# Start-up initialisation of the stacked query and key buffers: which engine clears and fills the constant rows, and the set-up semaphore counts

A Trainium2 kernel in raw Bass, reviewed for correctness before it was run.

## The reference

~~~python
import numpy as np
import jax
import jax.numpy as jnp
def _softmax(x, axis=-1):
    return jax.nn.softmax(x, axis=axis)
def _gelu(x):
    return jax.nn.gelu(x, approximate=True)
def _silu(x):
    return jax.nn.silu(x)
def _sigmoid(x):
    return jax.nn.sigmoid(x)
def _layernorm(x, axis=-1, eps=1e-05):
    m = jnp.mean(x, axis=axis, keepdims=True)
    v = jnp.var(x, axis=axis, keepdims=True)
    return (x - m) / jnp.sqrt(v + eps)
def _scatter_add(tgt, idx, src, axis=0):
    return tgt.at[idx].add(src)
def _segment_sum(src, seg, n):
    return jax.ops.segment_sum(src, seg, n)
kernel_name = 'mk_xattn_seq_d2_seqx_r8_058e45'
def setup_inputs(seed: int=0):
    np.random.seed(seed)
    _w = jnp.asarray
    def _rec_inputs():
        import jax
        import jax.numpy as jnp
        _rk = jax.random.key(seed)
        x = -0.0002928 + 1 * jax.random.normal(jax.random.fold_in(_rk, 1), (8, 256, 128), jnp.float32)
        _lenS = 256 - jax.random.randint(jax.random.fold_in(_rk, 7), (8,), 0, max(1, 256 // 4) + 1, jnp.int32)
        _lenS2 = 512 - jax.random.randint(jax.random.fold_in(_rk, 8), (8,), 0, max(1, 512 // 4) + 1, jnp.int32)
        _ctx_1024P = jax.random.normal(jax.random.fold_in(_rk, 11), (8, 16, 128), jnp.float32)
        _ctx_1024c = jax.random.dirichlet(jax.random.fold_in(_rk, 511), 0.3 * jnp.ones((16,), jnp.float32), (8, 512))
        _ctx_1024t = jnp.einsum('bsk,bkd->bsd', _ctx_1024c, _ctx_1024P)
        _ctx_1024t = _ctx_1024t * jax.lax.rsqrt(jnp.mean(jnp.square(_ctx_1024t)) + 1e-12) * 0.953939
        ctx_1024 = -1.39393e-06 + 0.999914 * (_ctx_1024t + 0.3 * jax.random.normal(jax.random.fold_in(_rk, 611), (8, 512, 128), jnp.float32))
        _validS = jnp.arange(256)[None, :] < _lenS[:, None]
        _validS2 = jnp.arange(512)[None, :] < _lenS2[:, None]
        _causal = jnp.tril(jnp.ones((256, 256), dtype=bool))
        mask_BxS2_bf1 = jnp.ones((8, 512), dtype=bool)
        return (x, ctx_1024, mask_BxS2_bf1)
    x, ctx_1024, mask_BxS2_bf1 = _rec_inputs()
    def _L0_xattn_setup():
        import jax, jax.numpy as jnp
        import numpy as np
        B, L, M, D, H, FF, W = (2, 256, 256, 128, 16, 512, 64)
        DH = D // H
        def _layernorm(x, g, b, eps=1e-05):
            mu = x.mean(-1, keepdims=True)
            var = ((x - mu) ** 2).mean(-1, keepdims=True)
            return (x - mu) / jnp.sqrt(var + eps) * g + b
        def _mha(qx, kx, wq, bq, wk, bk, wv, bv, wo, bo, mask, bias):
            Bq, Lq, _ = qx.shape
            Lk = kx.shape[1]
            q = (qx @ wq + bq).reshape(Bq, Lq, H, DH).transpose(0, 2, 1, 3)
            k = (kx @ wk + bk).reshape(Bq, Lk, H, DH).transpose(0, 2, 1, 3)
            v = (kx @ wv + bv).reshape(Bq, Lk, H, DH).transpose(0, 2, 1, 3)
            s = jnp.einsum('bhqd,bhkd->bhqk', q, k) / jnp.sqrt(jnp.asarray(DH, qx.dtype))
            if bias is not None:
                s = s + bias[None]
            if mask is not None:
                s = jnp.where(mask[None, None], s, jnp.asarray(-1000000000.0, qx.dtype))
            a = jax.nn.softmax(s, axis=-1)
            o = jnp.einsum('bhqk,bhkd->bhqd', a, v).transpose(0, 2, 1, 3).reshape(Bq, Lq, D)
            return o @ wo + bo
        def _forward(x, mem, swq, sbq, swk, sbk, swv, sbv, swo, sbo, cwq, cbq, cwk, cbk, cwv, cbv, cwo, cbo, w1, b1, w2, b2, g1, be1, g2, be2, g3, be3):
            i = jnp.arange(L)[:, None]
            j = jnp.arange(L)[None, :]
            mask = (j <= i) & (i - j < W)
            slopes = 2.0 ** (-8.0 * jnp.arange(1, H + 1, dtype=x.dtype) / H)
            bias = slopes[:, None, None] * (j - i).astype(x.dtype)[None]
            sa = _mha(x, x, swq, sbq, swk, sbk, swv, sbv, swo, sbo, mask, bias)
            x = _layernorm(x + sa, g1, be1)
            ca = _mha(x, mem, cwq, cbq, cwk, cbk, cwv, cbv, cwo, cbo, None, None)
            x = _layernorm(x + ca, g2, be2)
            ff = jax.nn.gelu(x @ w1 + b1, approximate=False) @ w2 + b2
            return _layernorm(x + ff, g3, be3)
        key = jax.random.key(seed)
        ks = jax.random.split(key, 16)
        s = 0.02
        inp = {'x': jax.random.normal(ks[0], (B, L, D), jnp.float32), 'mem': jax.random.normal(ks[1], (B, M, D), jnp.float32)}
        for n, k in zip(['swq', 'swk', 'swv', 'swo'], jax.random.split(ks[2], 4)):
            inp[n] = jax.random.normal(k, (D, D), jnp.float32) * s
        for n in ['sbq', 'sbk', 'sbv', 'sbo']:
            inp[n] = jnp.zeros((D,), jnp.float32)
        for n, k in zip(['cwq', 'cwk', 'cwv', 'cwo'], jax.random.split(ks[3], 4)):
            inp[n] = jax.random.normal(k, (D, D), jnp.float32) * s
        for n in ['cbq', 'cbk', 'cbv', 'cbo']:
            inp[n] = jnp.zeros((D,), jnp.float32)
        inp['w1'] = jax.random.normal(ks[4], (D, FF), jnp.float32) * s
        inp['b1'] = jnp.zeros((FF,), jnp.float32)
        inp['w2'] = jax.random.normal(ks[5], (FF, D), jnp.float32) * s
        inp['b2'] = jnp.zeros((D,), jnp.float32)
        for n in ['g1', 'g2', 'g3']:
            inp[n] = jnp.ones((D,), jnp.float32)
        for n in ['be1', 'be2', 'be3']:
            inp[n] = jnp.zeros((D,), jnp.float32)
        return inp
    _L0_xattn_all = _L0_xattn_setup()
    _L0_xattn_in = {k: v for k, v in _L0_xattn_all.items() if k in ('swq', 'sbq', 'swk', 'sbk', 'swv', 'sbv', 'swo', 'sbo', 'cwq', 'cbq', 'cwk', 'cbk', 'cwv', 'cbv', 'cwo', 'cbo', 'w1', 'b1', 'w2', 'b2', 'g1', 'be1', 'g2', 'be2', 'g3', 'be3')}
    del _L0_xattn_all
    def _L1_xattn_setup():
        import jax, jax.numpy as jnp
        import numpy as np
        EPS = 1e-06
        N_HEADS = 16
        def rmsnorm(x, g):
            return x * jax.lax.rsqrt(jnp.mean(x * x, axis=-1, keepdims=True) + EPS) * g
        key = jax.random.key(seed)
        ks = jax.random.split(key, 8)
        B, Tq, Tc, dq, dc, dm = (2, 256, 256, 128, 128, 128)
        query = jax.random.normal(ks[0], (B, Tq, dq), dtype=jnp.float32)
        context = jax.random.normal(ks[1], (B, Tc, dc), dtype=jnp.float32)
        context_mask = jnp.ones((B, Tc), dtype=bool)
        s = 0.02
        Wq = jax.random.normal(ks[2], (dq, dm), dtype=jnp.float32) * s
        Wk = jax.random.normal(ks[3], (dc, dm), dtype=jnp.float32) * s
        Wv = jax.random.normal(ks[4], (dc, dm), dtype=jnp.float32) * s
        Wo = jax.random.normal(ks[5], (dm, dq), dtype=jnp.float32) * s
        g_q = jnp.ones((dq,), dtype=jnp.float32)
        g_c = jnp.ones((dc,), dtype=jnp.float32)
        g_out = jnp.ones((dq,), dtype=jnp.float32)
        return dict(query=query, context=context, context_mask=context_mask, Wq=Wq, Wk=Wk, Wv=Wv, Wo=Wo, g_q=g_q, g_c=g_c, g_out=g_out)
    _L1_xattn_all = _L1_xattn_setup()
    _L1_xattn_in = {k: v for k, v in _L1_xattn_all.items() if k in ('Wq', 'Wk', 'Wv', 'Wo', 'g_q', 'g_c', 'g_out')}
    del _L1_xattn_all
    return {'x': x, 'ctx_1024': ctx_1024, 'mask_BxS2_bf1': mask_BxS2_bf1, 'L0_xattn_swq': _L0_xattn_in['swq'], 'L0_xattn_sbq': _L0_xattn_in['sbq'], 'L0_xattn_swk': _L0_xattn_in['swk'], 'L0_xattn_sbk': _L0_xattn_in['sbk'], 'L0_xattn_swv': _L0_xattn_in['swv'], 'L0_xattn_sbv': _L0_xattn_in['sbv'], 'L0_xattn_swo': _L0_xattn_in['swo'], 'L0_xattn_sbo': _L0_xattn_in['sbo'], 'L0_xattn_cwq': _L0_xattn_in['cwq'], 'L0_xattn_cbq': _L0_xattn_in['cbq'], 'L0_xattn_cwk': _L0_xattn_in['cwk'], 'L0_xattn_cbk': _L0_xattn_in['cbk'], 'L0_xattn_cwv': _L0_xattn_in['cwv'], 'L0_xattn_cbv': _L0_xattn_in['cbv'], 'L0_xattn_cwo': _L0_xattn_in['cwo'], 'L0_xattn_cbo': _L0_xattn_in['cbo'], 'L0_xattn_w1': _L0_xattn_in['w1'], 'L0_xattn_b1': _L0_xattn_in['b1'], 'L0_xattn_w2': _L0_xattn_in['w2'], 'L0_xattn_b2': _L0_xattn_in['b2'], 'L0_xattn_g1': _L0_xattn_in['g1'], 'L0_xattn_be1': _L0_xattn_in['be1'], 'L0_xattn_g2': _L0_xattn_in['g2'], 'L0_xattn_be2': _L0_xattn_in['be2'], 'L0_xattn_g3': _L0_xattn_in['g3'], 'L0_xattn_be3': _L0_xattn_in['be3'], 'L1_xattn_Wq': _L1_xattn_in['Wq'], 'L1_xattn_Wk': _L1_xattn_in['Wk'], 'L1_xattn_Wv': _L1_xattn_in['Wv'], 'L1_xattn_Wo': _L1_xattn_in['Wo'], 'L1_xattn_g_q': _L1_xattn_in['g_q'], 'L1_xattn_g_c': _L1_xattn_in['g_c'], 'L1_xattn_g_out': _L1_xattn_in['g_out']}
def reference(x, ctx_1024, mask_BxS2_bf1, L0_xattn_swq, L0_xattn_sbq, L0_xattn_swk, L0_xattn_sbk, L0_xattn_swv, L0_xattn_sbv, L0_xattn_swo, L0_xattn_sbo, L0_xattn_cwq, L0_xattn_cbq, L0_xattn_cwk, L0_xattn_cbk, L0_xattn_cwv, L0_xattn_cbv, L0_xattn_cwo, L0_xattn_cbo, L0_xattn_w1, L0_xattn_b1, L0_xattn_w2, L0_xattn_b2, L0_xattn_g1, L0_xattn_be1, L0_xattn_g2, L0_xattn_be2, L0_xattn_g3, L0_xattn_be3, L1_xattn_Wq, L1_xattn_Wk, L1_xattn_Wv, L1_xattn_Wo, L1_xattn_g_q, L1_xattn_g_c, L1_xattn_g_out):
    import jax
    import jax.numpy as jnp
    def _L0_xattn_ref(x, mem, swq, sbq, swk, sbk, swv, sbv, swo, sbo, cwq, cbq, cwk, cbk, cwv, cbv, cwo, cbo, w1, b1, w2, b2, g1, be1, g2, be2, g3, be3):
        import jax, jax.numpy as jnp
        import numpy as np
        B, L, M, D, H, FF, W = (2, 256, 256, 128, 16, 512, 64)
        DH = D // H
        def _layernorm(x, g, b, eps=1e-05):
            mu = x.mean(-1, keepdims=True)
            var = ((x - mu) ** 2).mean(-1, keepdims=True)
            return (x - mu) / jnp.sqrt(var + eps) * g + b
        def _mha(qx, kx, wq, bq, wk, bk, wv, bv, wo, bo, mask, bias):
            Bq, Lq, _ = qx.shape
            Lk = kx.shape[1]
            q = (qx @ wq + bq).reshape(Bq, Lq, H, DH).transpose(0, 2, 1, 3)
            k = (kx @ wk + bk).reshape(Bq, Lk, H, DH).transpose(0, 2, 1, 3)
            v = (kx @ wv + bv).reshape(Bq, Lk, H, DH).transpose(0, 2, 1, 3)
            s = jnp.einsum('bhqd,bhkd->bhqk', q, k) / jnp.sqrt(jnp.asarray(DH, qx.dtype))
            if bias is not None:
                s = s + bias[None]
            if mask is not None:
                s = jnp.where(mask[None, None], s, jnp.asarray(-1000000000.0, qx.dtype))
            a = jax.nn.softmax(s, axis=-1)
            o = jnp.einsum('bhqk,bhkd->bhqd', a, v).transpose(0, 2, 1, 3).reshape(Bq, Lq, D)
            return o @ wo + bo
        def _forward(x, mem, swq, sbq, swk, sbk, swv, sbv, swo, sbo, cwq, cbq, cwk, cbk, cwv, cbv, cwo, cbo, w1, b1, w2, b2, g1, be1, g2, be2, g3, be3):
            i = jnp.arange(L)[:, None]
            j = jnp.arange(L)[None, :]
            mask = (j <= i) & (i - j < W)
            slopes = 2.0 ** (-8.0 * jnp.arange(1, H + 1, dtype=x.dtype) / H)
            bias = slopes[:, None, None] * (j - i).astype(x.dtype)[None]
            sa = _mha(x, x, swq, sbq, swk, sbk, swv, sbv, swo, sbo, mask, bias)
            x = _layernorm(x + sa, g1, be1)
            ca = _mha(x, mem, cwq, cbq, cwk, cbk, cwv, cbv, cwo, cbo, None, None)
            x = _layernorm(x + ca, g2, be2)
            ff = jax.nn.gelu(x @ w1 + b1, approximate=False) @ w2 + b2
            return _layernorm(x + ff, g3, be3)
        return _forward(x, mem, swq, sbq, swk, sbk, swv, sbv, swo, sbo, cwq, cbq, cwk, cbk, cwv, cbv, cwo, cbo, w1, b1, w2, b2, g1, be1, g2, be2, g3, be3)
    def _L1_xattn_ref(query, context, context_mask, Wq, Wk, Wv, Wo, g_q, g_c, g_out):
        import jax, jax.numpy as jnp
        import numpy as np
        EPS = 1e-06
        N_HEADS = 16
        def rmsnorm(x, g):
            return x * jax.lax.rsqrt(jnp.mean(x * x, axis=-1, keepdims=True) + EPS) * g
        B, Tq, _ = query.shape
        Tc = context.shape[1]
        H = N_HEADS
        dm = Wq.shape[1]
        hd = dm // H
        scale = hd ** (-0.5)
        q_norm = rmsnorm(query, g_q)
        c_norm = rmsnorm(context, g_c)
        Q = (q_norm @ Wq).reshape(B, Tq, H, hd).transpose(0, 2, 1, 3)
        K = (c_norm @ Wk).reshape(B, Tc, H, hd).transpose(0, 2, 1, 3)
        V = (c_norm @ Wv).reshape(B, Tc, H, hd).transpose(0, 2, 1, 3)
        scores = jnp.einsum('bhqd,bhkd->bhqk', Q, K) * scale
        scores = jnp.where(context_mask[:, None, None, :], scores, -jnp.inf)
        attn = jax.nn.softmax(scores, axis=-1)
        attn = jnp.nan_to_num(attn, nan=0.0)
        out = jnp.einsum('bhqk,bhkd->bhqd', attn, V)
        out = out.transpose(0, 2, 1, 3).reshape(B, Tq, dm)
        out = out @ Wo
        return rmsnorm(query + out, g_out)
    x = _L0_xattn_ref(x, ctx_1024, L0_xattn_swq, L0_xattn_sbq, L0_xattn_swk, L0_xattn_sbk, L0_xattn_swv, L0_xattn_sbv, L0_xattn_swo, L0_xattn_sbo, L0_xattn_cwq, L0_xattn_cbq, L0_xattn_cwk, L0_xattn_cbk, L0_xattn_cwv, L0_xattn_cbv, L0_xattn_cwo, L0_xattn_cbo, L0_xattn_w1, L0_xattn_b1, L0_xattn_w2, L0_xattn_b2, L0_xattn_g1, L0_xattn_be1, L0_xattn_g2, L0_xattn_be2, L0_xattn_g3, L0_xattn_be3)
    x = _L1_xattn_ref(x, ctx_1024, mask_BxS2_bf1, L1_xattn_Wq, L1_xattn_Wk, L1_xattn_Wv, L1_xattn_Wo, L1_xattn_g_q, L1_xattn_g_c, L1_xattn_g_out)
    return x
_drawn_inputs = setup_inputs
def setup_inputs(seed=0):
    import zlib
    import numpy as np
    out = dict(_drawn_inputs(seed))
    spreads = {'L0_xattn_sbq': (0.0, 0.8),
     'L0_xattn_sbk': (0.0, 2.0),
     'L0_xattn_sbv': (0.0, 0.37),
     'L0_xattn_sbo': (0.0, 0.1),
     'L0_xattn_cbq': (0.0, 2.0),
     'L0_xattn_cbk': (0.0, 2.0),
     'L0_xattn_cbv': (0.0, 0.396),
     'L0_xattn_cbo': (0.0, 0.1),
     'L0_xattn_b1': (0.0, 0.402),
     'L0_xattn_b2': (0.0, 0.1),
     'L0_xattn_g1': (1.0, 0.2),
     'L0_xattn_be1': (0.0, 0.1),
     'L0_xattn_g2': (1.0, 0.2),
     'L0_xattn_be2': (0.0, 0.1),
     'L0_xattn_g3': (1.0, 0.2),
     'L0_xattn_be3': (0.0, 0.1),
     'L1_xattn_g_q': (1.0, 0.6),
     'L1_xattn_g_c': (1.0, 0.6),
     'L1_xattn_g_out': (1.0, 0.2)}
    factors = {'L0_xattn_swq': 8.0,
     'L0_xattn_swk': 8.0,
     'L0_xattn_swv': 3.82,
     'L0_xattn_cwq': 8.0,
     'L0_xattn_cwk': 8.0,
     'L1_xattn_Wq': 8.0,
     'L1_xattn_Wk': 8.0}
    for name, (base, spread) in spreads.items():
        noise = np.random.default_rng([zlib.crc32(name.encode()), seed]).standard_normal(out[name].shape)
        drawn = base * np.exp(spread * noise) if base else spread * noise
        out[name] = jnp.asarray(drawn.astype(out[name].dtype))
    for name, factor in factors.items():
        out[name] = (out[name] * factor).astype(out[name].dtype)
    return out
~~~

## The kernel before

This version passed the check below.

Parts that the change does not touch are left out, as marked.

~~~python
from contextlib import ExitStack
import numpy as np
import concourse.bass as bass
from concourse import mybir
ALU = mybir.AluOpType
ACT = mybir.ActivationFunctionType
AX = mybir.AxisListType
F32 = mybir.dt.float32
BF16 = mybir.dt.bfloat16
U8 = mybir.dt.uint8
B, LQ, LK, D, H, FF, WIN = 8, 256, 512, 128, 16, 512, 64
DH = D // H
P = 128
QT = LQ // P
CT_N = LK // P
BLK = WIN
NBLK = LQ // BLK
PAD = BLK
SCALE = float(DH) ** -0.5
NEG = -1.0e30
CAP = 1.0e20
TINY = 1.0e-30
LN_EPS, RMS_EPS = 1e-5, 1e-6
PAIRS = (3, 2, 1)
NG = sum(PAIRS)
ROW_X = DH * NG
ROWS_MAX = 96
ROW_M = 96
ROWS_ALL = ROW_M + 3
QUADS = H // 4
KEYS = (LQ, LK, LK)
TILES = (QUADS, H, H)
MAXT = (QT * QUADS, QT * H, QT * H)
PV_LAG = 5
# ... lines 35 to 70 left out
SLOTS = (self_slots(), cross_slots(CROSS_1, 9), cross_slots(CROSS_2, 13), cross_slots(CROSS_12, 9))
# ... lines 72 to 86 left out
ONE = PerUnit(1)
TWO = PerUnit(2)
SCORES = PerUnit(*TILES)
MAXIMA = PerUnit(*MAXT)
QUAD4 = PerUnit(QUADS)
THREE = PerUnit(3)
FIVE = PerUnit(5)
STACKS = PerUnit(32, 32, 48)
DMA1 = PerUnit(16)
STORES = PerUnit(16 * 6)
FFN = PerUnit(0, 1, 0)
# ... lines 98 to 120 left out
def two_layer_kernel(nc, a, out):
    with ExitStack() as ctx:
        def sb(name, shape, dt=F32):
            return ctx.enter_context(nc.sbuf_tensor(name, shape, dt))
        def sem(name):
            return ctx.enter_context(nc.semaphore(name))
        st = ctx.enter_context(nc.psum_tensor("st", [P, 2, 1024], F32))
        mx = ctx.enter_context(nc.psum_tensor("mx", [P, 2, 512], F32))
        pv = ctx.enter_context(nc.psum_tensor("pv", [P, 512], F32))
        misc = ctx.enter_context(nc.psum_tensor("misc", [P, 512], F32))
        misc_bf = misc[:, :].bitcast(BF16)
        kst = [sb(f"kst{i}", [P, H, LK], BF16) for i in range(2)]
        qst = [sb(f"qst{i}", [P, H, LQ], BF16) for i in range(2)]
        probs = sb("probs", [P, QUADS, 4 * 1024])
        vp = [sb(f"vp{i}", [P, 4, H, 32]) for i in range(2)]
# ... lines 136 to 139 left out
        xT = [sb(f"xT{i}", [P, PAD + LQ]) for i in range(2)]
        cT = [sb(f"cT{i}", [P, LK]) for i in range(2)]
        qf, kf = sb("qf", [P, LQ]), sb("kf", [P, LK])
        qr, kr = sb("qr", [P, LQ]), sb("kr", [P, LK])
        qs, ks = sb("qs", [P, 3, LQ], BF16), sb("ks", [P, 3, LK], BF16)
        negmax = sb("negmax", [P, QT, H])
        mcap = [sb(f"mcap{i}", [P, QT, H // 2]) for i in range(2)]
# ... lines 147 to 188 left out
        bet = [rows[:, 7 + i, :] for i in range(3)]
        kmu = sb("kmu", [B, LK], U8)
        kmask = sb("kmask", [B, LK], BF16)
        qd = nc.dram_tensor("q_parts", [P, NG, LQ], BF16).ap()
        kd = nc.dram_tensor("k_parts", [P, NG, LK], BF16).ap()
        kmd = nc.dram_tensor("key_mask_rows", [B, LK], BF16).ap()
# ... lines 195 to 197 left out
        x_loaded = sem("x_loaded")
        stack_consts = sem("stack_consts")
        mask_loaded, mask_made, mask_stored = sem("mask_loaded"), sem("mask_made"), sem("mask_stored")
        dve_set, pool_set = sem("dve_set"), sem("pool_set")
        weights_made = sem("weights_made")
        bias_product = sem("bias_product")
        bias_made = sem("bias_made")
        ctx_loaded = [sem("ctx_loaded0"), sem("ctx_loaded1")]
        x_copied = sem("x_copied")
        squares_summed = sem("squares_summed")
        means_made = sem("means_made")
        inputs_normed = sem("inputs_normed")
        names = ("V", "XT", "CT", "D", "Q", "K", "A", "O", "M0", "M1", "X2", "F")
        ready = {n: sem("ready_" + n) for n in names}
        taken = {n: sem("taken_" + n) for n in names}
        q_steps, k_steps = sem("q_steps"), sem("k_steps")
        parts_stored = sem("parts_stored")
        stacks_loaded = [sem("stacks_loaded0"), sem("stacks_loaded1")]
        zeros_loaded = [[sem(f"zeros_loaded{i}_{half}") for half in range(2)]
                        for i in range(2)]
        m_steps = [sem("m_steps0"), sem("m_steps1")]
        mrows_loaded = [sem("mrows_loaded0"), sem("mrows_loaded1")]
        scores_ready, exp_done = sem("scores_ready"), sem("exp_done")
        pv_done = sem("pv_done")
        maxin_ready, max_done = sem("maxin_ready"), sem("max_done")
        raw_ready = sem("raw_ready")
        den_steps = sem("den_steps")
        xb_ready = sem("xb_ready")
        x_ready = sem("x_ready")
        x2_steps = sem("x2_steps")
        hidden_ready, gelu_done = sem("hidden_ready"), sem("gelu_done")
        out_stored = sem("out_stored")
        waits_passed = sem("waits_passed")
        COUNT = {n: ONE for n in names}
        COUNT["CT"] = PerUnit(0, 1, 1)
        COUNT["X2"] = COUNT["F"] = FFN
        CREDIT = {n: int(n == "F") for n in names}
        DVE_SETS, POOL_SETS = 10, 6
        CTX_LOADS = PerUnit(0, 8, 8)
        SQUARES = PerUnit(0, 0, QT + CT_N)
        HALVES = ((0, H // 2), (H // 2, H))
        def alone(eng):
            eng.sem_inc(waits_passed, 1)
        def ctx_value(u):
            if isinstance(u.batch, int):
                return CTX_LOADS.at(u, 0) - 8 * u.parity + 16
            return CTX_LOADS.at(u, 16 - 8 * u.parity)
        def has(name, u):
            if u is None or (name == "CT" and u.stage == 0):
                return False
            return name not in ("X2", "F") or u.stage == 1
        def units(u, before, nxt, nxt2):
            return {"V": nxt, "M0": nxt, "M1": u if in_flight(u)[0] else None, "XT": nxt2, "CT": nxt2, "Q": nxt2, "K": nxt2,
                    "D": before, "A": before, "O": before, "X2": before, "F": before}
        block = ctx.enter_context(nc.Block())
        def const_loads():
            yield ident[:, :], a["c_ident"]
            yield win[:, :, :], a["w_in"]
            yield cols[:, :], a["columns"]
            yield wo[:, :, :], a["w_out"]
            yield identb[:, :], a["c_identb"]
            yield mask_t[:, :], a["c_mask_t"]
            yield mask_q[:, :, :], a["c_mask_q"]
            yield pick[:, :], a["c_pick"]
            yield rows[:, :, :], a["vectors"].rearrange("(o v) d -> o v d", o=1).to_broadcast([P, 10, D])
            yield w1[:, :], a["L0_xattn_w1"]
            yield w2[:, :, :], a["L0_xattn_w2"].rearrange("(f p) d -> p f d", p=P)
        CONSTS = 16 * len(list(const_loads()))
        @block.sync
        def _(sp):
            sp.dma_start(xs[:, :, :, :], a["x"].rearrange("b (t p) d -> p b t d", p=P)).then_inc(x_loaded, 16)
            for dst, src in const_loads():
                sp.dma_start(dst, src).then_inc(consts_loaded, 16)
            sp.dma_start(kmu[:, :], a["mask_BxS2_bf1"]).then_inc(mask_loaded, 16)
            sp.wait_ge(pool_set, POOL_SETS)
            sp.wait_ge(dve_set, DVE_SETS)
            for i in range(2):
                sp.dma_start(qst[i][ROW_X:ROW_X + 3, :, :], a["c_ones"]).then_inc(stack_consts, 16)
                sp.dma_start(kst[i][ROW_X:ROW_X + 3, :, 0:PAD + LQ], a["c_slopes"]).then_inc(stack_consts, 16)
            sp.wait_ge(mask_made, 1)
            sp.dma_start(kmd, kmask[:, :]).then_inc(mask_stored, 16)
            sp.wait_ge(mask_stored, 16)
            def load_context(u):
                if u is None or u.stage == 0:
                    return
                wait(sp, ready["CT"], COUNT["CT"].at(u, -1))
                wait(sp, inputs_normed, LAYER1.at(u, -1)) if u.stage == 2 else None
                sp.dma_start(cin[u.parity][:, :, :],
                             a["ctx_1024"][u.batch].rearrange("(t p) d -> p t d", p=P)
                             ).then_inc(ctx_loaded[u.parity], 16)
            def load_stacks(n, half):
                loaded = stacks_loaded[half]
                heads = slice(*HALVES[half])
                nk = KEYS[n.stage]
                col = PAD if n.stage == 0 else 0
                sp.dma_start(qst[n.parity][0:ROW_X, heads, :], qd_rows[:, heads, :]).then_inc(loaded, 16)
                sp.dma_start(kst[n.parity][0:ROW_X, heads, col:col + nk], kd_rows[:, heads, 0:nk]
                             ).then_inc(loaded, 16)
                extra = kst[n.parity][ROW_X:ROW_X + 3, heads, :]
                if n.stage == 1 and isinstance(n.batch, int) and n.batch < 2:
                    sp.dma_start(extra, a["c_zeros"]).then_inc(zeros_loaded[n.parity][half], 16)
                elif n.stage == 2:
                    src = kmd[n.batch].rearrange("(o p k) -> o p k", o=1, p=1)
                    sp.dma_start(extra[0:1, :, :], src.to_broadcast([1, H // 2, LK])).then_inc(loaded, 16)
            def load_maxima(u, half):
                sp.wait_ge(taken[f"M{half}"], ONE.whole(u))
                sp.dma_start(qst[u.parity][ROW_M:ROW_M + 3, slice(*HALVES[half]), :], mT[half][:, :]
                             ).then_inc(mrows_loaded[half], 16)
            def step(u):
                main, before, nxt, n = in_flight(u)
                if main:
                    load_maxima(u, 1)
                if n is not None:
                    nk = KEYS[n.stage]
# ... lines 312 to 347 left out
        def _(pe):
# ... lines 349 to 355 left out
            def scores(u, t):
# ... lines 357 to 359 left out
                dst = st[:, t % 2, :]
                k, q = kst[u.parity], qst[u.parity]
                if u.stage == 0:
                    for half in range(2):
# ... lines 364 to 367 left out
                        for j in (2 * half, 2 * half + 1):
                            for c in range(NBLK):
                                at = j * LQ + c * BLK
                                mm = nc.tensor.matmul(
                                    dst[:, at:at + BLK],
                                    k[0:ROWS_ALL, 4 * t + j, c * BLK:c * BLK + 2 * BLK],
                                    q[0:ROWS_ALL, 4 * t + j, c * BLK:(c + 1) * BLK],
                                    start=False, stop=(c == NBLK - 1), skip_group_check=True)
                else:
                    for c in range(CT_N):
                        mm = nc.tensor.matmul(dst[:, c * LQ:(c + 1) * LQ],
                                              k[0:ROWS_ALL, t, c * P:(c + 1) * P],
                                              q[0:ROWS_ALL, t, :], start=True, stop=True)
                mm.then_inc(scores_ready, 1)
            def max_scores(u, n):
# ... lines 383 to 388 left out
                dst = mx[:, n % 2, :]
                k, q = kst[u.parity], qst[u.parity]
                if u.stage == 0:
                    tile, quad = n % QT, n // QT
# ... lines 393 to 395 left out
                    for j in range(4):
                        for half in range(2):
                            c = 2 * tile + half
                            mm = nc.tensor.matmul(
                                dst[BLK * half:BLK * half + BLK, j * P:(j + 1) * P],
                                q[0:ROWS_MAX, 4 * quad + j, c * BLK:(c + 1) * BLK],
                                k[0:ROWS_MAX, 4 * quad + j, c * BLK:c * BLK + 2 * BLK],
                                start=False, stop=(j == 3), skip_group_check=True)
                else:
                    tile, head = n % QT, n // QT
                    mm = nc.tensor.matmul(dst, q[0:ROWS_MAX, head, tile * P:(tile + 1) * P],
                                          k[0:ROWS_MAX, head, :], start=True, stop=True)
                mm.then_inc(maxin_ready, 1)
            def weighted_values(u, quad, c):
# ... lines 410 to 504 left out
                elif u.stage == 3:
                    pe.wait_ge(taken["O"], ONE.at(u, -1))
            def step(u):
                main, before, nxt, n = in_flight(u)
                unit_of = units(u, before, nxt, n)
                last = None
                for slot in slots_of(u):
                    if slot.tile is not None and main:
                        if slot.tile == 13 and before is not None and before.stage == 1:
                            pe.wait_ge(gelu_done, FFN.whole(before))
                        scores(u, slot.tile)
                    todo = list(slot.maxima(nxt)) if nxt is not None else []
                    for k in todo[:1]:
                        max_scores(nxt, k)
                    for whose, quad, c in slot.values:
                        if whose == "own" and main:
                            weighted_values(u, quad, c)
                        elif whose == "before" and before is not None and before.stage > 0:
                            weighted_values(before, quad, c)
                    for k in todo[1:]:
                        max_scores(nxt, k)
                    if slot.hidden and before is not None and before.stage == 1:
                        pe.wait_ge(exp_done, SCORES.at(u, 12))
                        hidden(before)
                    for name in slot.small:
                        v = unit_of[name]
                        if not has(name, v):
                            continue
                        if last is None:
                            bank_free(u)
                        else:
                            pe.wait_ge(taken[last[0]], COUNT[last[0]].whole(last[1]) + CREDIT[last[0]])
                        small(name, v)
                        last = (name, v)
            pe.wait_ge(dve_set, DVE_SETS)
            pe.wait_ge(pool_set, POOL_SETS)
            pe.wait_ge(stack_consts, 64)
            schedule(pe, step)
        @block.scalar
        def _(act):
            act.wait_ge(consts_loaded, CONSTS)
            act.wait_ge(dve_set, DVE_SETS)
            act.wait_ge(pool_set, POOL_SETS)
            def take(name, u):
                s = u.stage
                if name == "V":
                    act.wait_ge(ready["V"], ONE.whole(u))
                    wait(act, pv_done, QUAD4.at(u, -QUADS))
                    for gg in range(2):
                        for r in range(2):
                            heads = slice(4 * (2 * r + gg), 4 * (2 * r + gg) + 4)
                            ins = nc.scalar.copy(
                                vp[u.parity][:, :, heads, 16 * gg:16 * gg + DH],
                                misc[:, :].rearrange("p (c h d) -> p c h d", c=4, h=H)[:, :, heads, :])
                    ins.then_inc(taken["V"], 1)
                elif name == "CT":
                    act.wait_ge(ready["CT"], COUNT["CT"].whole(u))
                    nc.scalar.copy(cT[u.parity][:, :], misc[:, :]).then_inc(taken["CT"], 1)
                elif name in ("Q", "K"):
                    n = LQ if name == "Q" else KEYS[s]
                    dst, parts, steps = (qf, qs, q_steps) if name == "Q" else (kf, ks, k_steps)
                    act.wait_ge(ready[name], ONE.whole(u))
                    wait(act, steps, THREE.at(u, 0))
                    wait(act, parts_stored, STORES.at(u, 0))
                    for k, to in enumerate((dst[:, 0:n], parts[:, 0, 0:n])):
                        if s == 2:
                            ins = nc.scalar.copy(to, misc[:, 0:n])
                        else:
                            col = 2 * s + (name == "K")
                            ins = nc.scalar.activation(to, misc[:, 0:n], ACT.Identity, bias=cols[:, col:col + 1])
                    ins.then_inc(taken[name], 1)
                elif name == "A":
                    act.wait_ge(ready["A"], ONE.whole(u))
# ... lines 578 to 600 left out
                            wait(act, pv_done, QUAD4.at(u, quad + 1 - QUADS))
                        nc.scalar.activation(probs[:, quad, j * 1024:(j + 1) * 1024], st[:, t % 2, :],
                                             ACT.Exp, scale=SCALE).then_inc(exp_done, 1)
                    if slot.tile in (0, 1, 2) and n is not None and n.stage == 2:
                        square_inputs(n, slot.tile)
                    if slot.hidden and before is not None and before.stage == 1:
                        act.wait_ge(hidden_ready, FFN.whole(before))
                        act.wait_ge(taken["F"], FFN.at(before, 0) + CREDIT["F"])
                        for f in range(FF // P):
                            ins = nc.scalar.activation(hT[:, f, :], st[:, 1, f * LQ:(f + 1) * LQ], ACT.Gelu,
                                                       bias=cols[:, 6 + f:7 + f])
                        ins.then_inc(gelu_done, 1)
                    for name in slot.small:
                        if has(name, unit_of[name]):
                            take(name, unit_of[name])
            schedule(act, step)
        @block.vector
        def _(dve):
            nc.vector.memset(zero[:, :], 0.0).then_inc(dve_set, 1)
            dve.wait_ge(consts_loaded, CONSTS)
            dve.wait_ge(dve_set, 1)
            for i, (n, col) in enumerate((("q2", 4), ("k2", 5), ("v2", 5))):
                nc.vector.tensor_scalar(w[n], win[:, 6 + i, :], cols[:, col:col + 1], None, ALU.mult
                                        ).then_inc(weights_made, 1)
            for s in range(2):
                nc.vector.tensor_scalar(bvb[:, s, :], zero[:, :], cols[:, 10 + s:11 + s], None, ALU.add
                                        ).then_inc(bias_made, 1)
            for i in range(2):
                nc.vector.memset(xT[i][:, 0:PAD], 0.0).then_inc(dve_set, 1)
            nc.vector.memset(minushalf[:, :], -0.5).then_inc(dve_set, 1)
            dve.wait_ge(mask_loaded, 16)
            nc.vector.tensor_scalar(kmask[:, :], kmu[:, :], -NEG, NEG, ALU.mult, ALU.add).then_inc(mask_made, 1)
            dve.wait_ge(bias_product, 1)
            for s in range(2):
                nc.vector.tensor_tensor(bo2[s][:, :], misc[:, s * D:(s + 1) * D], bob[s], ALU.add
                                        ).then_inc(bias_made, 1)
            for i in range(2):
                nc.vector.memset(kst[i][0:ROWS_MAX, :, :].bitcast(mybir.dt.uint32), 0).then_inc(dve_set, 1)
                nc.vector.memset(kst[i][ROW_M:ROWS_ALL, :, :], 1.0).then_inc(dve_set, 1)
            dve.wait_ge(dve_set, 8)
            dve.wait_ge(pool_set, POOL_SETS)
            for i in range(2):
                for gg in range(2):
                    for r in range(2):
                        heads = slice(4 * (2 * r + gg), 4 * (2 * r + gg) + 4)
                        ins = nc.vector.memset(vp[i][:, :, heads, 16 * gg + DH:16 * gg + 2 * DH], 1.0)
                ins.then_inc(dve_set, 1)
            dve.sem_inc(taken["F"], 1)
            def maximum(u, n):
                dve.wait_ge(maxin_ready, MAXIMA.at(u, n + 1))
                if n % (MAXT[u.stage] // 2) == 0:
                    wait(dve, m_steps[n // (MAXT[u.stage] // 2)], FIVE.at(u, 0))
                tile = n % QT
                if u.stage == 0:
                    quad = n // QT
                    ins = nc.vector.tensor_reduce(negmax[:, tile, 4 * quad:4 * quad + 4],
                                                  mx[:, n % 2, :].rearrange("p (h k) -> p h k", h=4),
                                                  AX.X, ALU.max, negate=True)
                else:
                    ins = nc.vector.tensor_reduce(negmax[:, tile, n // QT:n // QT + 1], mx[:, n % 2, :],
                                                  AX.X, ALU.max, negate=True)
                ins.then_inc(max_done, 1)
            def split_maxima(u, half):
                steps, cap, rest = m_steps[half], mcap[half][:, :, :], mrest[half][:, :, :]
                dve.wait_ge(max_done, MAXIMA.at(u, MAXT[u.stage] * (half + 1) // 2))
                wait(dve, ready[f"M{half}"], ONE.at(u, 0))
                src = negmax[:, :, slice(*HALVES[half])]
                part = [msplit[half][:, :, i * H // 2:(i + 1) * H // 2] for i in range(3)]
                nc.vector.tensor_scalar(cap, src, CAP, None, ALU.min).then_inc(steps, 1)
                nc.vector.tensor_scalar(part[0], src, CAP, None, ALU.min).then_inc(steps, 1)
                dve.wait_ge(steps, FIVE.at(u, 2))
                nc.vector.tensor_tensor(rest, cap, part[0], ALU.subtract).then_inc(steps, 1)
                nc.vector.tensor_tensor(part[1], cap, part[0], ALU.subtract).then_inc(steps, 1)
                dve.wait_ge(steps, FIVE.at(u, 4))
                nc.vector.tensor_tensor(part[2], rest, part[1], ALU.subtract).then_inc(steps, 1)
            def take_raw(u):
# ... lines 677 to 729 left out
                        att[:, :, :].rearrange("p t (r h d) -> p (t r) h d", r=2, d=DH),
                        both[:, :, 0:64].rearrange("p g (h d) -> p g h d", d=DH),
                        rden[:, :, :].rearrange("p g (h o) -> p g h o", o=1).to_broadcast([P, 4, 8, DH]),
                        ALU.mult).then_inc(taken["D"], 1)
                elif name == "O":
                    statistics(attn_norm, u, "O", xb, (xb_ready, ONE.whole(u)), u.stage == 2)
                elif name in ("M0", "M1"):
                    half = int(name[1])
                    dve.wait_ge(ready[name], ONE.whole(u))
                    wait(dve, mrows_loaded[half], DMA1.at(u, 0))
                    nc.vector.tensor_copy(mT[half][:, :], misc_bf[0:3 * H // 2, 0:LQ]).then_inc(taken[name], 1)
                elif name == "F":
                    statistics(ffn_norm, u, "F", x2b, (x2_steps, FFN2.whole(u)), False)
            def step(u):
                main, before, nxt, n = in_flight(u)
                unit_of = units(u, before, nxt, n)
                for slot in slots_of(u):
                    if slot.split is not None and unit_of[f"M{slot.split}"] is not None:
                        split_maxima(unit_of[f"M{slot.split}"], slot.split)
                    if slot.raw and before is not None:
                        take_raw(before)
                    for k in (slot.maxima(nxt) if nxt is not None else ()):
                        maximum(nxt, k)
                    for name in slot.small:
                        if has(name, unit_of[name]):
                            take(name, unit_of[name])
                    if slot.norm and before is not None:
                        apply_norm(attn_norm, before, before.stage == 2)
                if before is not None and before.stage == 1:
                    apply_norm(ffn_norm, before, False)
            schedule(dve, step)
        @block.gpsimd
        def _(pool):
            for i in range(2):
                nc.gpsimd.memset(vp[i][:, :, :, :], 0.0).then_inc(pool_set, 1)
                nc.gpsimd.memset(qst[i][0:ROWS_MAX, :, :].bitcast(mybir.dt.uint32), 0).then_inc(pool_set, 1)
                nc.gpsimd.memset(msplit[i][:, :, :], 0.0).then_inc(pool_set, 1)
            pool.wait_ge(x_loaded, 16)
            pool.wait_ge(pool_set, POOL_SETS)
            pool.wait_ge(dve_set, 4)
            def rows_of(t):
                return t.rearrange("p (o d) -> p o d", o=1).to_broadcast([P, QT, D])
            def copy_input(u):
                if u.stage > 0:
                    pool.wait_ge(x_ready, PerUnit(1, 1, 0).whole(Unit(u.stage - 1, u.batch, 0)))
                wait(pool, ready["XT"], ONE.at(u, 0))
                alone(pool)
                nc.gpsimd.tensor_copy(xin[:, :, :], xs[:, u.batch, :, :]).then_inc(x_copied, 1)
            def norm_inputs(u):
                means = PerUnit(0, 0, 2)
                pool.wait_ge(squares_summed, SQUARES.whole(u))
                alone(pool)
                nc.gpsimd.tensor_scalar(nms[:, :], nsum[:, :], 1.0 / D, RMS_EPS, ALU.mult, ALU.add
                                        ).then_inc(means_made, 1)
                pool.wait_ge(means_made, means.at(u, 1))
                nc.gpsimd.tensor_tensor(nrs[:, :], nms[:, :], minushalf[:, 0:QT + CT_N], ALU.pow
                                        ).then_inc(means_made, 1)
                pool.wait_ge(means_made, means.at(u, 2))
                wait(pool, ready["CT"], COUNT["CT"].at(u, 0))
                r = nrs[:, :].rearrange("p (t o) -> p t o", o=1).to_broadcast([P, QT + CT_N, D])
                nc.gpsimd.tensor_tensor(xn[:, :, :], xin[:, :, :], r[:, 0:QT, :], ALU.mult)
                nc.gpsimd.tensor_tensor(cn[:, :, :], cin[u.parity][:, :, :], r[:, QT:, :], ALU.mult
                                        ).then_inc(inputs_normed, 1)
            def split(u, src, rest, parts, n, have, steps):
                pool.wait_ge(have, ONE.whole(u))
                nc.gpsimd.tensor_tensor(rest[:, 0:n], src[:, 0:n], parts[:, 0, 0:n], ALU.subtract).then_inc(steps, 1)
                nc.gpsimd.tensor_tensor(parts[:, 1, 0:n], src[:, 0:n], parts[:, 0, 0:n], ALU.subtract
                                        ).then_inc(steps, 1)
                pool.wait_ge(steps, THREE.at(u, 2))
                nc.gpsimd.tensor_tensor(parts[:, 2, 0:n], rest[:, 0:n], parts[:, 1, 0:n], ALU.subtract
                                        ).then_inc(steps, 1)
            def residual(u):
                wait(pool, taken["O"], ONE.at(u, 0))
                alone(pool)
                if u.stage < 2:
                    pool.wait_ge(bias_made, 4)
                    ins = nc.gpsimd.tensor_tensor(xb[:, :, :], xs[:, u.batch, :, :], rows_of(bo2[u.stage][:, :]),
                                                  ALU.add)
                else:
                    ins = nc.gpsimd.tensor_copy(xb[:, :, :], xs[:, u.batch, :, :])
                ins.then_inc(xb_ready, 1)
            def root(chain, u, square):
                pool.wait_ge(chain.stats, chain.n_stats.whole(u))
                alone(pool)
                if square:
                    nc.gpsimd.tensor_scalar(chain.ms[:, :], chain.ysum[:, :], 1.0 / D, RMS_EPS, ALU.mult, ALU.add
                                            ).then_inc(chain.root, 1)
                else:
                    src = chain.bag[:, :, 1:2].rearrange("p t o -> p (t o)")
                    nc.gpsimd.tensor_scalar(chain.ms[:, :], src, LN_EPS, None, ALU.add).then_inc(chain.root, 1)
                pool.wait_ge(chain.root, chain.two.at(u, 1))
                nc.gpsimd.tensor_tensor(chain.rs[:, :], chain.ms[:, :], minushalf[:, 0:QT], ALU.pow
                                        ).then_inc(chain.root, 1)
            def scale(chain, u, g):
                pool.wait_ge(chain.normed, chain.two.whole(u))
                nc.gpsimd.tensor_tensor(chain.zg[:, :, :], chain.z[:, :, :], rows_of(gam[g]), ALU.mult
                                        ).then_inc(chain.scaled, 1)
            def finish_attention(u):
# ... lines 828 to 835 left out
                if u.stage == 0:
                    alone(pool)
                    nc.gpsimd.tensor_tensor(xs[:, u.batch, :, :], attn_norm.zg[:, :, :], rows_of(bet[0]), ALU.add
                                            ).then_inc(x_ready, 1)
                else:
                    wait(pool, ready["X2"], FFN.at(u, 0)) if isinstance(u.batch, int) else None
                    nc.gpsimd.tensor_tensor(x2[:, :, :], attn_norm.zg[:, :, :], rows_of(bet[1]), ALU.add
                                            ).then_inc(x2_steps, 1)
                    pool.wait_ge(x2_steps, FFN2.at(u, 1))
                    nc.gpsimd.tensor_tensor(x2b[:, :, :], x2[:, :, :], rows_of(b2b), ALU.add).then_inc(x2_steps, 1)
            def finish_feed_forward(u):
                root(ffn_norm, u, False)
                scale(ffn_norm, u, 2)
                pool.wait_ge(ffn_norm.scaled, FFN.whole(u))
                alone(pool)
                nc.gpsimd.tensor_tensor(xs[:, u.batch, :, :], ffn_norm.zg[:, :, :], rows_of(bet[2]), ALU.add
                                        ).then_inc(x_ready, 1)
            def step(u):
# ... lines 854 to 863 left out
                if n is not None:
                    split(n, qf, qr, qs, LQ, taken["Q"], q_steps)
                    split(n, kf, kr, ks, KEYS[n.stage], taken["K"], k_steps)
                if before is not None:
                    if not first:
                        finish_attention(before)
                    if before.stage == 1:
                        finish_feed_forward(before)
            schedule(pool, step)
def shape_constants():
    bf = np.dtype("bfloat16")
    c = {}
    c["c_ident"] = np.eye(P, dtype=np.float32)
    c["c_identb"] = np.eye(P, dtype=np.float32).astype(bf)
    j = np.arange(2 * BLK)[:, None]
    i = np.arange(BLK)[None, :]
    band = (j <= i + BLK) & (j > i)
    first = band & (j >= BLK)
    c["c_mask_t"] = np.where(np.concatenate([first] + [band] * (NBLK - 1), 1), 0.0, NEG).astype(bf)
    c["c_mask_q"] = np.where(np.stack([np.concatenate([first.T, band.T]), np.concatenate([band.T, band.T])], 1),
                             0.0, NEG).astype(bf)
    pick = np.zeros((P, 72), np.float32)
    for gg in range(2):
        for j4 in range(4):
            for d in range(DH):
                pick[32 * j4 + 16 * gg + d, DH * (4 * gg + j4) + d] = 1.0
            pick[32 * j4 + 16 * gg + DH, 64 + 4 * gg + j4] = 1.0
    c["c_pick"] = pick
    slope = 2.0 ** (-8.0 * np.arange(1, H + 1) / H)
    place = np.arange(PAD + LQ) - (PAD + LQ) // 2
    rest = (slope[:, None] * place[None, :] / SCALE)
    parts = []
    for _ in range(3):
        parts.append(rest.astype(bf))
        rest = rest - parts[-1].astype(np.float64)
    c["c_slopes"] = np.stack(parts)
    c["c_ones"] = np.ones((3, H, LQ), bf)
    c["c_zeros"] = np.zeros((3, H // 2, LK), bf)
    return c
def kernel(**inputs):
    import concourse.bacc as _bacc
    from concourse import mybir as _mybir
    from concourse.bass_utils import run_bass_kernel_spmd as _run
    nc = _bacc.Bacc("TRN2", target_bir_lowering=False, num_devices=1)
    given = dict(inputs)
    def take(*names):
        return [np.asarray(given.pop(n)) for n in names]
    given["w_in"] = np.stack(take("L0_xattn_swq", "L0_xattn_swk", "L0_xattn_swv", "L0_xattn_cwq", "L0_xattn_cwk",
                                  "L0_xattn_cwv", "L1_xattn_Wq", "L1_xattn_Wk", "L1_xattn_Wv"), 1)
    given["w_out"] = np.stack(take("L0_xattn_swo", "L0_xattn_cwo", "L1_xattn_Wo"), 1)
    given["columns"] = np.concatenate(
        [v.reshape(-1, P).T for v in take("L0_xattn_sbq", "L0_xattn_sbk", "L0_xattn_cbq", "L0_xattn_cbk",
                                          "L1_xattn_g_q", "L1_xattn_g_c", "L0_xattn_b1",
                                          "L0_xattn_sbv", "L0_xattn_cbv")], 1)
    given["vectors"] = np.stack(take("L0_xattn_sbo", "L0_xattn_cbo", "L0_xattn_b2", "L0_xattn_g1", "L0_xattn_g2",
                                     "L0_xattn_g3", "L1_xattn_g_out", "L0_xattn_be1", "L0_xattn_be2",
                                     "L0_xattn_be3"))
    given.update(shape_constants())
    arrays, args = {}, {}
    for name, value in given.items():
        value = np.ascontiguousarray(value)
        arrays[f"in_{name}_dram"] = value
        args[name] = nc.dram_tensor(f"in_{name}_dram", value.shape, _mybir.dt.from_np(value.dtype),
                                    kind="ExternalInput").ap()
    out = nc.dram_tensor("out_0_dram", (B, LQ, D), F32, kind="ExternalOutput").ap()
    two_layer_kernel(nc, args, out)
    r = _run(nc, [arrays], core_ids=[0])
    return r.results[0]["out_0_dram"]
~~~

## The change

The change takes the clearing of the two large key stacks off the vector engine, which is busy during set-up with weight scaling, mask conversion and bias sums. GpSimd, which already clears the query stacks, now zeroes rows 0 to 95 of `kst`. The rows of ones at `ROW_M` are loaded by DMA from a widened `c_ones` constant. The set-up counts `DVE_SETS`, `POOL_SETS` and the `stack_consts` threshold follow the new distribution of work.

~~~diff
--- before.py
+++ after.py
@@ -231,9 +231,9 @@
         COUNT = {n: ONE for n in names}
         COUNT["CT"] = PerUnit(0, 1, 1)
         COUNT["X2"] = COUNT["F"] = FFN
         CREDIT = {n: int(n == "F") for n in names}
-        DVE_SETS, POOL_SETS = 10, 6
+        DVE_SETS, POOL_SETS = 6, 8
         CTX_LOADS = PerUnit(0, 8, 8)
         SQUARES = PerUnit(0, 0, QT + CT_N)
         HALVES = ((0, H // 2), (H // 2, H))
         def alone(eng):
@@ -268,12 +268,14 @@
             sp.dma_start(xs[:, :, :, :], a["x"].rearrange("b (t p) d -> p b t d", p=P)).then_inc(x_loaded, 16)
             for dst, src in const_loads():
                 sp.dma_start(dst, src).then_inc(consts_loaded, 16)
             sp.dma_start(kmu[:, :], a["mask_BxS2_bf1"]).then_inc(mask_loaded, 16)
+            for i in range(2):
+                sp.dma_start(kst[i][ROW_M:ROWS_ALL, :, :], a["c_ones"]).then_inc(stack_consts, 16)
             sp.wait_ge(pool_set, POOL_SETS)
             sp.wait_ge(dve_set, DVE_SETS)
             for i in range(2):
-                sp.dma_start(qst[i][ROW_X:ROW_X + 3, :, :], a["c_ones"]).then_inc(stack_consts, 16)
+                sp.dma_start(qst[i][ROW_X:ROW_X + 3, :, :], a["c_ones"][:, :, 0:LQ]).then_inc(stack_consts, 16)
                 sp.dma_start(kst[i][ROW_X:ROW_X + 3, :, 0:PAD + LQ], a["c_slopes"]).then_inc(stack_consts, 16)
             sp.wait_ge(mask_made, 1)
             sp.dma_start(kmd, kmask[:, :]).then_inc(mask_stored, 16)
             sp.wait_ge(mask_stored, 16)
@@ -537,9 +539,9 @@
                         small(name, v)
                         last = (name, v)
             pe.wait_ge(dve_set, DVE_SETS)
             pe.wait_ge(pool_set, POOL_SETS)
-            pe.wait_ge(stack_consts, 64)
+            pe.wait_ge(stack_consts, 96)
             schedule(pe, step)
         @block.scalar
         def _(act):
             act.wait_ge(consts_loaded, CONSTS)
@@ -633,12 +635,9 @@
             dve.wait_ge(bias_product, 1)
             for s in range(2):
                 nc.vector.tensor_tensor(bo2[s][:, :], misc[:, s * D:(s + 1) * D], bob[s], ALU.add
                                         ).then_inc(bias_made, 1)
-            for i in range(2):
-                nc.vector.memset(kst[i][0:ROWS_MAX, :, :].bitcast(mybir.dt.uint32), 0).then_inc(dve_set, 1)
-                nc.vector.memset(kst[i][ROW_M:ROWS_ALL, :, :], 1.0).then_inc(dve_set, 1)
-            dve.wait_ge(dve_set, 8)
+            dve.wait_ge(dve_set, 4)
             dve.wait_ge(pool_set, POOL_SETS)
             for i in range(2):
                 for gg in range(2):
                     for r in range(2):
@@ -762,8 +761,9 @@
         def _(pool):
             for i in range(2):
                 nc.gpsimd.memset(vp[i][:, :, :, :], 0.0).then_inc(pool_set, 1)
                 nc.gpsimd.memset(qst[i][0:ROWS_MAX, :, :].bitcast(mybir.dt.uint32), 0).then_inc(pool_set, 1)
+                nc.gpsimd.memset(kst[i][0:ROWS_MAX, :, :].bitcast(mybir.dt.uint32), 0).then_inc(pool_set, 1)
                 nc.gpsimd.memset(msplit[i][:, :, :], 0.0).then_inc(pool_set, 1)
             pool.wait_ge(x_loaded, 16)
             pool.wait_ge(pool_set, POOL_SETS)
             pool.wait_ge(dve_set, 4)
@@ -896,9 +896,9 @@
     for _ in range(3):
         parts.append(rest.astype(bf))
         rest = rest - parts[-1].astype(np.float64)
     c["c_slopes"] = np.stack(parts)
-    c["c_ones"] = np.ones((3, H, LQ), bf)
+    c["c_ones"] = np.ones((3, H, LK), bf)
     c["c_zeros"] = np.zeros((3, H // 2, LK), bf)
     return c
 def kernel(**inputs):
     import concourse.bacc as _bacc
~~~

## The check

The check is the build for the chip, then a run in the instruction-level simulator with its race detector on. The run must end, and the outputs must be finite and agree with the reference within bounds. The ways it can end:

A. it passes
B. a data race: two accesses to the same memory (SBUF, PSUM or DRAM) that nothing orders, a PSUM bank conflict among them
C. a semaphore race: a wait that different increments can meet, or an increment or clear that is not ordered with a wait and can change what the wait sees
D. deadlock or hang: instructions wait on each other for ever, whether the build finds the cycle, the simulator stops, or the run times out
E. NaN or inf turns up in an output or on the way
F. wrong values: finite, but they differ from the reference by more than the check allows
G. a read of memory that was never written or still holds another tile's data, or an access out of bounds
H. the build refuses the kernel: no space, an operand or instruction that the hardware rules do not allow, or a check of the builder such as low-precision accumulation
I. the chip stops the program with an error

## The review, before the run

Only set-up code changes, so the questions are who now initialises `kst`, what orders that against its users, and whether every count still matches.

**Counts.**
- `dve_set`: `zero` gives 1, the two `xT` pads give 3, `minushalf` gives 4, and the two `vp` groups (one increment each, on the last memset) give 6. `DVE_SETS` is 6.
- `pool_set`: four memsets (`vp`, `qst`, `kst`, `msplit`) in each of two trips give 8. `POOL_SETS` is 8.
- `stack_consts`: two early DMAs into `kst` rows 96 to 98, two into `qst` and two of slopes make six times 16, or 96. `pe.wait_ge(stack_consts, 96)` is the full total, so no partial mix of DMA completions can meet it.
- `dve.wait_ge(dve_set, 4)` is reachable, since four increments precede it in DVE order. The pool's own `pool.wait_ge(dve_set, 4)` still means `zero`, both pads and `minushalf`. Increments 5 and 6 come after DVE's own wait for 4, so they cannot stand in for earlier ones.

**`kst` rows 0 to 95.** The writer is now `nc.gpsimd.memset(kst[i][0:ROWS_MAX, ...])`. The later writers are the slopes DMA into rows 48 to 50 and `load_stacks` into rows 0 to 47. Both are issued on SP after `sp.wait_ge(pool_set, POOL_SETS)`. The reader, PE, also waits for `pool_set` at 8. The memset that used to be covered by `dve_set` is therefore covered by `pool_set` everywhere it matters.

**`kst` rows 96 to 98.** The early SP DMA is issued without any wait. This is the place that deserves the least trust. The pool memset covers partitions 0 to 95 and the DMA covers 96 to 98, so they share no byte even if they run together. The old DVE memset of these rows is gone. `load_maxima` writes rows 96 to 98 of `qst`, not of `kst`. The PE reads of `k[0:ROWS_ALL, ...]` follow the wait for 96. Nothing reads these rows before they are written.

**`qst` rows 48 to 50.** These are still loaded after both set-up waits, hence after the pool memset of `qst`.

**`vp`.** The pool zeroes it, and DVE writes the ones columns only after `dve.wait_ge(pool_set, POOL_SETS)`. ACT waits for both totals before its first copy.

**`misc`.** DVE reads the bias product into `bo2` before the `vp` memsets. PE waits for `dve_set` at 6, and that last increment comes from a later instruction of the in-order DVE queue. The `bo2` reads thus stay ahead of the main schedule's first write to `misc`, as before.

**Deadlock.** The pool memsets wait for nothing. DVE needs the constant loads, the key-mask load, `bias_product` and `pool_set`; SP issues those loads before its first wait. Pool's wait for 4 is met before DVE waits for the pool. The bias product on PE is in omitted, unchanged code. No cycle appears in the lines shown.

**Shapes and dtypes.**
- `c_ones` is now `[3, 16, 512]` bf16 and matches `kst[i][96:99, :, :]`.
- The query load slices it with `[:, :, 0:LQ]` to `[3, 16, 256]`. The last dimension stays contiguous, in runs of 512 bytes.
- `c_ones` is not part of `const_loads()`, so `CONSTS` does not move.
- The uint32 view of `kst` is `[96, 16, 256]`, the same form already accepted on GpSimd for `qst`. It is SBUF, which GpSimd may write.

**Numerics.** Zeros and bf16 ones are bit-identical to the former contents. Slopes cover columns 0 to 319, and the remaining columns of rows 48 to 50 keep the pool's zeros.

The remaining risk is an omitted line that uses `c_ones` at its old shape or a literal set-up count. The visible uses go through the named constants, were updated or, like the pool's own `pool.wait_ge(dve_set, 4)`, are literals that still hold.

Chances: A 93%, B 2%, C 1%, D 1%, E 0.5%, F 0.5%, G 1%, H 1%, I 0%.

Forecast: A.

## The result

The version passed the check.

## Which parts matter

Each of these was run through the same check:

- the change without its part at lines 272 to 272 (from `sp.wait_ge(pool_set, POOL_SETS)`) of the kernel before: deadlocked ("DeadlockException: Deadlock detected! / simulate(): machine quiescent with 27 timeline(s) still parked — deadlock: /   core 0 I-10129: parked on SemWait { wait: SyncWait { sync_type: semaphore, id: 141, ant_name: Some("taken_Q"), wait_mode: sem_ge_imm, wait_value: Some(1), wait_reg: None }, receive_overhead_ns: 35 }")
- the change without its part at lines 275 to 275 (from `sp.dma_start(qst[i][ROW_X:ROW_X + 3, :, :], a["c_ones"]).then_inc(stac`) of the kernel before: was refused by the build ("AssertionError: in_.size() = 24576, out.size() = 12288 in_.shape = (3, 16, 512), out.shape = (3, 16, 256) /   line 929, in kernel: two_layer_kernel(nc, args, out) /   line 266, in two_layer_kernel: @block.sync")
- the change without its part at lines 637 to 640 (from `for i in range(2):`) of the kernel before: failed with a data race ("RaceCondition: Single-core race (core 0) / WRITE(kst0) without proper synchronization with prior op WRITE(kst0) which is Pool instruction #7, but this WRITE is only synchronized with Pool instructions through #4. / Prior Instruction I-10123 :  PL Memset out=[dt.uint32@kst0_set:[[4096, 96], [1, 4096]]] mode=Const constant=0  update:S[pool_set]++1")

## Why

**Clearing `kst` rows 0 to 95.** GpSimd now writes them with `nc.gpsimd.memset(kst[i][0:ROWS_MAX, :, :].bitcast(mybir.dt.uint32), 0).then_inc(pool_set, 1)`. The next writers are SP's slope loads (rows 48 to 50) and later `load_stacks` (rows 0 to 47, and for some units rows among 48 to 50 through `extra`). Both come after `sp.wait_ge(pool_set, POOL_SETS)`. PE makes the same wait before `schedule(pe, step)`.

With four memsets in each of two trips, 8 is the full total, so no subset can meet it. The last `kst` memset is the seventh increment. A `POOL_SETS` left at 6 would no longer have covered it (not run).

**Handing over the clear.** The run that kept the old vector-engine block at lines 637 to 640 failed with a data race on `kst0`. The prior write is the Pool memset `dt.uint32@kst0_set:[[4096, 96], [1, 4096]]`: 96 partitions of 4096 words, which is 16 × 512 bf16 elements. The later write is "only synchronized with Pool instructions through #4", while the memset is #7.

The message does not name the later instruction. The restored DVE memset fits: in DVE's order it stands before `dve.wait_ge(pool_set, POOL_SETS)`. The clear had to move rather than be duplicated. The restored memset of ones would also have met the early DMA on rows 96 to 98 with nothing shown to order them; no run reports that pair.

**Ones in rows 96 to 98.** The early DMAs `sp.dma_start(kst[i][ROW_M:ROWS_ALL, :, :], a["c_ones"])` wait for nothing. They need no order against the Pool memset, because that stops at row 95. In the lines shown, the only order needed is before PE's reads of `k[0:ROWS_ALL, ...]`, and `pe.wait_ge(stack_consts, 96)` gives it: six DMAs of 16.

The run without the early DMAs deadlocked. In code order, SP issues four DMAs, worth 64. PE stands at `pe.wait_ge(stack_consts, 96)`, before `schedule(pe, step)`. The quoted waiter needs `taken_Q` at 1. ACT raises that only after its wait on `ready["Q"]`, which a scheduled PE step should raise, though those PE lines are left out. So the waiter waits for ACT, ACT for PE, and PE for 32 counts that no instruction sends. The message prints one of 27 parked timelines; the rest of the chain is read from the code.

Leaving the threshold at 64 would have allowed PE to start after any 64 of the 96 counts (not run).

**The widened constant.** `c_ones` grew to `[3, 16, 512]` for `kst`. `qst` needs 256 columns, hence `a["c_ones"][:, :, 0:LQ]`. Without that slice the build refused the copy: `in_.size() = 24576, out.size() = 12288`.

**Vector-engine count.** `dve_set` now receives 1 for `zero`, 2 for the pads, 1 for `minushalf` and 2 for `vp`, which makes 6. `dve.wait_ge(dve_set, 4)` and the pool's wait for 4 are both met by instructions earlier in DVE's order. `DVE_SETS` left at 10 would never have been reached (not run).

**Not settled.** The evidence does not show whether start-up became faster, or how the unnamed later write came to be ordered behind Pool through #4 in the failing run. The omitted lines are vouched for only by the pass.

## On a chip

The simulator accepted a GpSimd memset of partitions 0 to 95 beside a DMA into partitions 96 to 98 with no order between them; on a chip this rests on the two sharing no byte, which the code shows, and on the separate engine and DMA ports stated in the Trainium skill's "SBUF — State Buffer". No chip run is shown, so neither correct output on a chip nor any gain in start-up time is shown.

## The review in hindsight

The forecast was right. The deciding step was to name the place of least trust, the DMA issued without a wait, and close it with row ranges: "The pool memset covers partitions 0 to 95 and the DMA covers 96 to 98, so they share no byte". The second was "The old DVE memset of these rows is gone", said of rows 96 to 98, together with the finding that `pool_set` now covers rows 0 to 95. The left-out-part run bears on rows 0 to 95: keeping the DVE block gives a race on `kst0` with the Pool memset of those rows.

The counts of 6, 8 and 96 came from listing every increment, and the deadlock with the early DMAs removed confirms that 96 needs all six. The shape check on `c_ones[:, :, 0:LQ]` matches the build refusal seen without it. One gap shows: the review gives `load_stacks` rows 0 to 47 of `kst`, though through `extra` it also writes among rows 48 to 50. The same SP wait covers those writes, so the conclusion stands.

## What to carry to other kernels

When initialisation moves from one engine to another, remove the old write in the same change and find the wait that now covers each later writer and reader; two engines clearing the same bytes without an order is a race even if both write zeros. Recount every set-up semaphore from its increments, since a threshold higher than its producers can reach parks every engine that waits on it and can deadlock the kernel. When a shared constant is widened, check the shape at every other use. A write without a wait can be sound if its partitions are disjoint from every unordered access, so work out the ranges.
